# A change to a kernel

A Trainium2 kernel in raw Bass. Each change is traced through the code before it is run; then its result is given, and at the end why.

## The inputs

From the reference program:

~~~python
kernel_name = 'mk_adaln_d1_jaxref_r4_9f3fa3'
~~~

The reference program's inputs, by name, type and shape:

~~~text
L0_attn_x: float32 [1, 4096, 256]
L0_attn_mem: float32 [64, 256]
L0_attn_wq: float32 [256, 256]
L0_attn_wk: float32 [256, 256]
L0_attn_wv: float32 [256, 256]
L0_attn_wo: float32 [256, 256]
L0_attn_w1: float32 [1024, 256]
L0_attn_b1: float32 [1024]
L0_attn_w2: float32 [256, 1024]
L0_attn_b2: float32 [256]
L0_attn_lin1: float32 [256, 256]
L0_attn_lin2: float32 [256, 256]
L0_attn_alpha: float32 []
L0_attn_theta: float32 []
L0_ffn_wg: float32 [64, 256]
L0_ffn_shared_w1: float32 [1536, 256]
L0_ffn_shared_w2: float32 [256, 768]
L0_ffn_expert_w1: float32 [64, 1536, 256]
L0_ffn_expert_w2: float32 [64, 256, 768]
L0_c: float32 [1, 256]
L0_wmod: float32 [256, 1536]
~~~

## The kernel

This version passes the check below. Parts that the changes do not touch are left out, as marked.

~~~python
import math
from contextlib import ExitStack
import concourse.bass as bass
from concourse import mybir
F32 = mybir.dt.float32
F32R = mybir.dt.float32r
BF16 = mybir.dt.bfloat16
I32 = mybir.dt.int32
U32 = mybir.dt.uint32
ALU = mybir.AluOpType
ACT = mybir.ActivationFunctionType
AX = mybir.AxisListType.X
P = 128
D = 256
DC = D // P
HID = 1024
# ... lines 17 to 20 left out
TOKENS = 4096
TILES = TOKENS // P
CH = 512
TPC = CH // P
CHUNKS = TOKENS // CH
# ... lines 26 to 28 left out
FFN = 768
FC = FFN // P
# ... lines 31 to 38 left out
def wait_past(engine, sem, value):
    if isinstance(value, int) and value <= 0:
        return
    engine.wait_ge(sem, value)
# ... lines 43 to 45 left out
def flat(a):
    names = "abcd"[:len(a.shape) - 1]
    return a.rearrange(f"p {' '.join(names)} -> p ({' '.join(names)})")
def mm_split(nc, out, w, x, first, last):
    pairs = ((w[0], x[0]), (w[0], x[1]), (w[1], x[0]))
    for i, (a, b) in enumerate(pairs):
        ins = nc.tensor.matmul(out, a, b, start=first and i == 0, stop=last and i == 2, skip_group_check=True)
    return ins
# ... lines 54 to 79 left out
    def sb(where, name, shape, dt=F32):
        return where.enter_context(nc.sbuf_tensor(name, shape, dt))
# ... lines 82 to 90 left out
        "b2c": sb(inner, "b2c", [P, DC]),
    }
def cut(pair, *at):
    return tuple(t[at] for t in pair)
def memory_stage(nc, T, buf, psum, S):
    with ExitStack() as ctx:
        def sb(name, shape, dt=F32):
            return ctx.enter_context(nc.sbuf_tensor("a_" + name, shape, dt))
        def split(name, shape):
            return sb(name + "_high", shape, F32R), sb(name + "_low", shape, F32R)
        w1T, w2T, mod, ident, b1c, b2c = (buf[k] for k in ("w1T", "w2T", "mod", "ident", "b1c", "b2c"))
# ... lines 102 to 121 left out
        om, dz, zb, sg = (buf["early"][:, p * HID:(p + 1) * HID] for p in range(4))
# ... lines 123 to 131 left out
        xTs = split("xT", [P, DC, P])
# ... lines 133 to 145 left out
        swaT = sb("swaT", [P, DC, P])
# ... lines 147 to 153 left out
        with ExitStack() as at_first:
            raw = [at_first.enter_context(nc.sbuf_tensor(f"a_raw{i}", [P, HID], F32))[:] for i in range(8)]
# ... lines 156 to 164 left out
        def bank(b, n=CH):
            return psum[b][:, 0:n]
# ... lines 167 to 169 left out
        def mm(out, lhsT, rhs, first, last):
            return nc.tensor.matmul(out, lhsT, rhs, start=first, stop=last, skip_group_check=True)
# ... lines 172 to 189 left out
        def _(sp):
# ... lines 191 to 224 left out
            def keep_swaT(n):
                if known(n, 1):
                    sp.wait_ge(S("swaT"), n + 1)
                    sp.dma_start(T["swaT"][bass.ds((n - 1) * P, P), :], flat(swaT[:])).then_inc(S("swaT_out"), 16)
# ... lines 229 to 262 left out
            sp.wait_ge(S("om"), LAST + 1)
# ... lines 264 to 271 left out
        def _(pool):
# ... lines 273 to 303 left out
            pool.iota(slot_id[:, 1:2], pattern=[[0, 1]], base=TOKENS + P, channel_multiplier=1).then_inc(S("slot_id"), 1)
# ... lines 305 to 315 left out
            def body(n, q, pairs):
# ... lines 317 to 325 left out
                pool.tensor_tensor(prob[:], prob[:], prec[:].unsqueeze(2).to_broadcast([P, HEADS, 2 * P]),
                                   ALU.mult).then_inc(S("prob"), 1)
                pool.wait_ge(S("sg"), n + 1)
                if known(n, 1):
                    wait_past(pool, S("hT_mm"), 2 * n)
                    wait_past(pool, S("h_low"), n)
                    pool.tensor_tensor(h[:], zb[:], sg[:], ALU.mult).then_inc(S("h"), 1)
                pool.wait_ge(S("om"), n + 1)
                pool.wait_ge(S("h"), n + 1)
                pool.tensor_tensor(om[:], h[:], om[:], ALU.mult).then_inc(S("h_om"), 1)
                pool.wait_ge(S("h_om"), n + 1)
                wait_past(pool, S("dz"), 2 * n)
                pool.tensor_tensor(gp[:], om[:], sg[:], ALU.add).then_inc(S("gp"), 1)
# ... lines 339 to 354 left out
        def _(act):
            act.wait_ge(S("cond_in"), 16)
            act.activation(cond_s[:], cond[:], ACT.Sigmoid).then_inc(S("cond_s"), 1)
            def weight_high(name, raw, high):
                act.wait_ge(S(name), 16)
                act.copy(high, raw).then_inc(S("w_high"), 1)
            def turned(n):
# ... lines 362 to 364 left out
                act.copy(flat(xT[:]), bank(6, D)).then_inc(S("xT"), 1)
                wait_past(act, S("z_mm"), 2 * n)
                act.copy(flat(xTs[0][:]), bank(6, D)).then_inc(S("xT_high"), 1)
            def normalise(n, p, loads):
                act.wait_ge(S(f"x_in{p}"), loads * 16)
                m = n - 1
                act.activation(psum[6][:, D:2 * D], x_in[p][:], ACT.Identity, scale=rstd[:, bass.ds(m, 1)],
                               bias=offset[:, bass.ds(m, 1)]).then_inc(S("xn"), 1)
            def error_high(m, pm):
                act.wait_ge(S("e"), m + 1)
                wait_past(act, S("dW_mm"), 4 * m - 4 - 4 * pm)
                act.copy(es[pm][0][:], e[:]).then_inc(S("e_high"), 1)
                act.wait_ge(S("eT_mm"), m + 1)
                wait_past(act, S("dh_mm"), 2 * m)
                act.copy(flat(eT[0][:]), bank(2, D)).then_inc(S("eT_high"), 1)
                wait_past(act, S("swaT_out"), (m - 1) * 16)
                act.copy(flat(swaT[:]), psum[2][:, D:2 * D]).then_inc(S("swaT"), 1)
            def dz_high(m, pm):
# ... lines 383 to 386 left out
                elif not known(m, 2):
                    act.wait_ge(S("stats"), CHUNKS)
# ... lines 389 to 392 left out
            def body(n, q, pairs):
# ... lines 394 to 405 left out
                if known(n, 1):
                    act.wait_ge(S("v_mm"), n + 1)
                    wait_past(act, S("o_mm"), n)
                    act.copy(v[:, p, :], bank(1, D)).then_inc(S("v"), 1)
# ... lines 410 to 412 left out
                act.copy(xms[q][0][:], xm[:]).then_inc(S("xm_high"), 1)
# ... lines 414 to 422 left out
                if not known(n, 1):
                    act.wait_ge(S("v_mm"), n + 1)
                    act.copy(v[:, p, :], bank(1, D)).then_inc(S("v"), 1)
# ... lines 426 to 428 left out
                act.activation(om[:], zb[:], ACT.Sigmoid, scale=-1.0).then_inc(S("om"), 1)
# ... lines 430 to 438 left out
                act.copy(flat(probT[:, 2:4, :, :]), bank(2)).then_inc(S("probT_hi"), 1)
                for g in range(2):
                    act.wait_ge(S("hT_mm"), 2 * n + g + 1)
                    wait_past(act, S("pred_mm"), n)
                    act.copy(flat(hT[0][:, 4 * g:4 * g + 4, :]), bank(3 + g)).then_inc(S("hT_high"), 1)
# ... lines 444 to 451 left out
                act.copy(hsp[p][0][:], h[:]).then_inc(S("h_high"), 1)
# ... lines 453 to 455 left out
                act.copy(swa[:], psum[7][:, D:2 * D]).then_inc(S("swa"), 1)
# ... lines 457 to 469 left out
            for g in range(4):
                if g == 2:
                    for k in range(DC):
                        act.wait_ge(S("w1_new"), k + 1)
                        act.copy(w1T[0][:, k, :], dW1T[:, k, :]).then_inc(S("w_high"), 1)
                act.wait_ge(S("w2T_mm"), g + 1)
                act.copy(flat(w2T[0][:, 2 * g:2 * g + 2, :]), bank(g)).then_inc(S("w_high"), 1)
        @block.vector
        def _(dve):
# ... lines 479 to 491 left out
            dve.tensor_tensor(cond_s[:], cond_s[:], cond[:], ALU.mult).then_inc(S("cond_silu"), 1)
# ... lines 493 to 500 left out
            def deviations(call, chunks):
# ... lines 502 to 504 left out
                dve.scalar_tensor_tensor(out=offset[:, cols], in0=moments[:, cols, 0], scalar=-1.0, in1=rstd[:, cols],
                                         op0=ALU.mult, op1=ALU.mult).then_inc(S("offset"), 1)
            def modulate(n):
                dve.wait_ge(S("xn"), n)
                xn = psum[6][:, D:2 * D]
                dve.tensor_tensor(xn, xn, mod[:, 1, :], ALU.mult).then_inc(S("xm_scaled"), 1)
# ... lines 511 to 519 left out
            def error_low(m, pm):
# ... lines 521 to 525 left out
                dve.wait_ge(S("swaT"), m + 1)
                dve.tensor_tensor(flat(eT[1][:]), bank(2, D), flat(eT[0][:]).bitcast(F32), ALU.subtract)\
                   .then_inc(S("eT_low"), 1)
            def grad_z(m):
# ... lines 530 to 533 left out
                for g in range(2):
                    dve.wait_ge(S("dh_mm"), 2 * m + g + 1)
                    dve.tensor_tensor(dz[:, g * CH:(g + 1) * CH], bank((7, 0)[g]), gp[:, g * CH:(g + 1) * CH],
                                      ALU.mult).then_inc(S("dz"), 1)
# ... lines 538 to 549 left out
            def body(n, q, pairs):
# ... lines 551 to 574 left out
                dve.tensor_scalar(npeak[:], peak[:], -1.0, None, ALU.mult).then_inc(S("npeak"), 1)
# ... lines 576 to 578 left out
                for g in range(2):
                    dve.wait_ge(S("z_mm"), 2 * n + g + 1)
                    wait_past(dve, S("h"), n)
                    wait_past(dve, S("om"), n)
# ... lines 583 to 592 left out
                if first:
# ... lines 594 to 597 left out
                    dve.tensor_tensor(h[:], zb[:], sg[:], ALU.mult).then_inc(S("h"), 1)
# ... lines 599 to 656 left out
            dve.tensor_scalar(step[:], theta[:], -1.0, None, ALU.mult).then_inc(S("rates"), 1)
# ... lines 658 to 664 left out
            for k in range(DC):
                dve.wait_ge(S("w2_kept"), k + 1)
                dve.scalar_tensor_tensor(out=dW2[:, k, :], in0=dW2[:, k, :], scalar=step[:, 0:1],
                                         in1=w2_again[k], op0=ALU.mult, op1=ALU.add).then_inc(S("w2_new"), 1)
            gather_dW(LAST + 1, dW1T, (5, 6, 7, 0))
            for k in range(DC):
                dve.wait_ge(S("dW"), 4 * LAST + 6 + 2 * k)
                dve.wait_ge(S("w1_kept"), k + 1)
                dve.scalar_tensor_tensor(out=dW1T[:, k, :], in0=dW1T[:, k, :], scalar=step[:, 0:1],
                                         in1=w1_again[k], op0=ALU.mult, op1=ALU.add).then_inc(S("w1_new"), 1)
            dve.wait_ge(S("db_mm"), 1)
            dve.tensor_scalar(db[:], bank(4, HC + DC), step[:, 0:1], None, ALU.mult).then_inc(S("db"), 1)
# ... lines 677 to 679 left out
            dve.scalar_tensor_tensor(out=b2c[:], in0=b2c[:], scalar=keep[:, 0:1], in1=db[:, HC:HC + DC],
                                     op0=ALU.mult, op1=ALU.add).then_inc(S("b_new"), 1)
# ... lines 682 to 693 left out
        def _(pe):
# ... lines 695 to 738 left out
            def gradient_w1(b, tiles, banks):
                pe.wait_ge(S("xm_low"), b - 1 + len(tiles))
                pe.wait_ge(S("dz_low"), 2 * (b - 1 + len(tiles)))
                for j in range(4):
                    yield j
                    for t, at in enumerate(tiles):
                        ins = mm_split(nc, bank(banks[j]),
                                       cut(xms[at], slice(None), slice((j // 2) * P, (j // 2 + 1) * P)),
                                       cut(dzs[t], slice(None), slice((j % 2) * CH, (j % 2 + 1) * CH)),
# ... lines 748 to 761 left out
            def values(n):
# ... lines 763 to 766 left out
                for k in range(DC):
                    ins = mm_split(nc, bank(1, D), cut(xTs, slice(None), k, slice(None)),
                                   cut(wv, slice(None), k, slice(None)), k == 0, k == DC - 1)
                ins.then_inc(S("v_mm"), 1)
            def hidden_layer(n, g, ks):
                for k in ks:
                    ins = mm_split(nc, bank(5 + g), cut(xTs, slice(None), k, slice(None)),
                                   cut(w1T, slice(None), k, slice(g * CH, (g + 1) * CH)), k == 0, k == DC - 1)
                if ks[-1] == DC - 1:
                    ins.then_inc(S("z_mm"), 1)
            def body(n, q, pairs):
# ... lines 778 to 782 left out
                for j in range(4):
                    for k in range(DC):
                        ins = mm(psum[0][:, j * P:(j + 1) * P], wqk[:, j // 2, k, (j % 2) * P:(j % 2 + 1) * P],
# ... lines 786 to 796 left out
                for c in range(DC):
                    for i, (left, right) in enumerate(((0, 0), (0, 1), (1, 0))):
                        for b in range(2):
                            rows = slice(b * DH, (b + 1) * DH)
                            ins = mm(psum[3 + b][:, c * D:(c + 1) * D], qT[left][rows, c, :], kT[right][rows, c, :, :],
# ... lines 802 to 843 left out
                for c in range(DC):
                    for t in range(2):
                        for b in range(2):
                            hd = 2 * c + b
                            ins = mm(psum[5][b * DH:(b + 1) * DH, c * P:(c + 1) * P],
# ... lines 849 to 853 left out
                for k in range(HC):
# ... lines 855 to 858 left out
                    ins = mm_split(nc, bank(7, D), cut(hT, slice(None), k, slice(None)),
                                   cut(w2T, slice(None), k, slice(None)), k == 0, k == HC - 1)
# ... lines 861 to 864 left out
                for k in range(DC):
                    ins = mm(psum[7][:, D:2 * D], oT[:, k, :], woT[:, k, :], k == 0, k == DC - 1)
# ... lines 867 to 884 left out
            for j in range(HC):
                mm(psum[4][:, j:j + 1], dz_sum[:, j * P:(j + 1) * P], ones[:, 0:1], True, True)
            for j in range(DC):
                ins = mm(psum[4][:, HC + j:HC + j + 1], e_sum[:, j * P:(j + 1) * P], ones[:, 0:1], True, True)
# ... lines 889 to 896 left out
def token_stage(nc, T, buf, psum, S):
    with ExitStack() as ctx:
        def sb(name, shape, dt=F32):
            return ctx.enter_context(nc.sbuf_tensor("b_" + name, shape, dt))
# ... lines 901 to 907 stand in the diff
        before = sb("before", [P, P], BF16)
        every = sb("every", [P, P], BF16)
        slot_base = sb("slot_base", [P, E])
# ... lines 911 to 913 left out
        xTs = split("xT", [P, TPC, D])
        swaT = sb("swaT", [P, TPC, D])
        hidden = buf["early"][:].rearrange("p (j n) -> p j n", j=HC)
        h2 = split("h2", [P, HC, CH])
        om = sb("om", [P, TPC, D])
        g1 = sb("g1", [P, TPC, D])
        g2 = sb("g2", [P, TPC, D])
        x = sb("x", [P, TPC, D])
        x2 = sb("x2", [P, TPC, D])
# ... lines 923 to 926 left out
        hm = sb("hm", [P, TPC, D])
        hT = sb("hT", [P, DC, CH])
        hTs = split("hT", [P, DC, CH])
# ... lines 930 to 946 left out
        def bank(b, n=CH):
            return psum[b][:, 0:n]
        def mm(out, lhsT, rhs, first, last):
            return nc.tensor.matmul(out, lhsT, rhs, start=first, stop=last, skip_group_check=True)
        def wide(a, n):
            return a.unsqueeze(2).to_broadcast([P, TPC, n])
        def rows_of(a):
# ... lines 954 to 961 stand in the diff
        s1_raw, at = [], 0
        for t in (row, buf["last_row"], hT):
            n = min(math.prod(t.shape[1:]), DC * 2 * FFN - at)
            s1_raw.append((slice(at, at + n), flat(t[:])[:, 0:n]))
            at += n
        s2_raw = hidden[:, 0:FC // 2, :].rearrange("p j n -> p (j n)")
        base = g2
        x_rows = T["x"].rearrange("(c t p) d -> p (c t) d", p=P, t=TPC)
        xT_tiles = T["xT"].rearrange("(c t p) d -> p (c t) d", p=P, t=TPC)
        swaT_tiles = T["swaT"].rearrange("(c t p) d -> p (c t) d", p=P, t=TPC)
# ... lines 972 to 978 left out
        def _(sp):
            def tiles(c):
                return bass.ds(c * TPC, TPC)
            def load_xT(c):
# ... lines 983 to 989 stand in the diff
                sp.dma_start(x[:], x_rows[:, tiles(c), :]).then_inc(S("x_in"), 16)
            def store(c):
# ... lines 992 to 1001 stand in the diff
            sp.wait_ge(S("h2_low"), 4)
            sp.dma_start(s2_raw, T["s2T"].rearrange("p k n -> p (k n)")).then_inc(S("s2_in"), 16)
            load_xT(2)
            load_swaT(1)
            load(1)
            with sp.Fori(1, CHUNKS - 2) as c:
                load_xT(c + 2)
                load_swaT(c + 1)
                store(c)
                load(c + 1)
            load_swaT(CHUNKS - 1)
            store(CHUNKS - 2)
            load(CHUNKS - 1)
            store(CHUNKS - 1)
            sp.wait_ge(S("gT_low"), CHUNKS * FC)
            sp.dma_start(buf["early"][:, 0:DC * 2 * FFN], T["e1T"][0].rearrange("p k f -> p (k f)"))\
              .then_inc(S("w1_first"), 16)
            sp.wait_ge(S("row_out"), (CHUNKS - 1) * LIST)
            sp.wait_ge(S("level0"), 16 * TPC)
            sp.dma_start(first_rows(buf), slot_rows(T, 0)).then_inc(S("x_first"), 16)
            sp.wait_ge(S("base_out"), 16 * (CHUNKS - 1))
# ... lines 1023 to 1025 left out
        def _(pool):
# ... lines 1027 to 1030 left out
            pool.affine_select(out=before[:], in_=before[:], compare_op=ALU.is_gt, fill=0.0, base=0,
                               pattern=[[1, P]], channel_multiplier=-1)
            pool.iota(slot_base[:], pattern=[[-CAP, E]], base=E * CAP, channel_multiplier=0,
                      allow_small_or_imprecise_dtypes=True)
            pool.iota(token[:], pattern=[[P, TPC]], base=0, channel_multiplier=1).then_inc(S("route_const"), 1)
            def tokens(c, row):
                if not isinstance(c, int) or c > 1:
# ... lines 1038 to 1051 left out
            with pool.Fori(2, CHUNKS) as c:
                tokens(c, row)
                scatter(c, row, index, range(TOPK), lambda k: S("row_out"))
            tokens(CHUNKS, buf["last_row"])
            scatter(CHUNKS, buf["last_row"], buf["last_index"], range(HELD), lambda k: S(f"level{k}"))
            pool.wait_ge(S("row_out"), (CHUNKS - 1) * LIST)
# ... lines 1058 to 1060 left out
        def _(act):
            def late(c):
                for g in range(2):
                    act.wait_ge(S("hT_mm"), 2 * c - 1 + g)
# ... lines 1065 to 1070 stand in the diff
            def copy_rows(c, hm, row):
                wait_past(act, S("row_out"), (c - 1) * LIST)
                act.copy(row[:, :, 0:D], hm[:]).then_inc(S("row_x"), 1)
            def late_shared(c, banks):
                def high(j):
                    act.wait_ge(S("gT"), (c - 1) * FC + j + 1)
                    act.copy(gTs[0][:, j, :], gT[:, j, :]).then_inc(S("gT_high"), 1)
                for j in range(FC):
                    act.wait_ge(S("sh_mm"), (c - 1) * 2 * FC + 2 * j + 1)
                    wait_past(act, S("gT"), (c - 1) * FC + max(j - 1, 0))
                    act.activation(sil[j % 2], bank(banks[2 * j]), ACT.Silu).then_inc(S("sil"), 1)
                    if j > 0:
                        high(j - 1)
                high(FC - 1)
# ... lines 1085 to 1093 stand in the diff
                        act.activation(hidden[:, j, :], bank(BANK_Z[j]), ACT.Silu, bias=b1c[:, j:j + 1])\
                           .then_inc(S("h2"), 1)
                    if j > 0:
                        act.wait_ge(S("h2"), c * HC + j)
                        wait_past(act, S("om_mm"), 2 * c)
                        act.copy(h2[0][:, j - 1, :], hidden[:, j - 1, :]).then_inc(S("h2_high"), 1)
                if after:
                    late(c)
                if not after:
# ... lines 1103 to 1113 stand in the diff
                        if g == 1:
# ... lines 1115 to 1122 stand in the diff
            act.copy(flat(s2T[0][:]), s2_raw).then_inc(S("s2_high"), 1)
            act.wait_ge(S("s2_low"), 1)
            body(1, True, True)
            with act.Fori(2, CHUNKS - 1) as c:
                body(c, True, True)
            body(CHUNKS - 1, True, False)
            late(CHUNKS)
            act.copy(buf["last_row"][:, :, 0:D], hm_last[:]).then_inc(S("row_x"), 1)
            late_shared(CHUNKS, BANK_END)
        @block.vector
        def _(dve):
            def clamps():
                dve.tensor_scalar(mod[:, 4, :], mod[:, 4, :], 1.0, None, ALU.add)
                clamp = g1
                for j, g in enumerate((2, 5)):
                    dve.scalar_tensor_tensor(out=clamp[:, j, :], in0=mod[:, g, :], scalar=-1.0, in1=mod[:, g, :],
                                             op0=ALU.mult, op1=ALU.max).then_inc(S("clamped"), 1)
                    dve.wait_ge(S("clamped"), 3 * j + 1)
                    dve.tensor_scalar(clamp[:, j, :], clamp[:, j, :], 0.25, None, ALU.max)
                    dve.tensor_scalar(mod[:, g, :], mod[:, g, :], 0.0, 2.0, ALU.is_ge, ALU.mult)\
                       .then_inc(S("clamped"), 1)
                    dve.wait_ge(S("clamped"), 3 * j + 2)
                    dve.scalar_tensor_tensor(out=mod[:, g, :], in0=mod[:, g, :], scalar=-1.0, in1=clamp[:, j, :],
                                             op0=ALU.add, op1=ALU.mult).then_inc(S("clamped"), 1)
                dve.wait_ge(S("clamped"), 6)
            dve.wait_ge(S("route_const"), 1)
            def low(out, raw, high):
                return dve.tensor_tensor(out, raw, high.bitcast(F32), ALU.subtract)
            def x_low(c):
                dve.wait_ge(S("xT_high"), c + 1)
                low(xTs[1][:], xT[:], xTs[0][:]).then_inc(S("xT_low"), 1)
            def h2_low(c):
                for g in range(4):
                    dve.wait_ge(S("h2_high"), c * HC + 2 * g + 2)
                    part = slice(2 * g, 2 * g + 2)
                    low(flat(h2[1][:, part, :]), flat(hidden[:, part, :]), flat(h2[0][:, part, :]))\
                        .then_inc(S("h2_low"), 1)
            def route(c, row):
# ... lines 1161 to 1166 left out
                low(flat(hTs[1][:]), flat(hT[:]), flat(hTs[0][:])).then_inc(S("hT_low"), 1)
# ... lines 1168 to 1172 left out
                dve.tensor_tensor(gate[:], gate[:], wide(grec[:], E), ALU.mult).then_inc(S("gate"), 1)
# ... lines 1174 to 1191 left out
                dve.tensor_tensor(row[:, :, D:D + E], gate[:], wide(wrec[:], E), ALU.mult).then_inc(S("weight"), 1)
            def slots_of(c, index):
# ... lines 1194 to 1201 left out
                dve.scalar_tensor_tensor(out=fits[:], in0=rank[:], scalar=float(CAP), in1=chosen[:],
                                         op0=ALU.is_lt, op1=ALU.mult)
# ... lines 1204 to 1206 left out
                dve.tensor_tensor(slot[:], slot[:], fits[:], ALU.mult).then_inc(S("slot"), 1)
                wait_apart(dve, S("slot"), c, S("passed_dve"))
                for t in range(TPC):
                    ins = dve.max(slot8[:, t, :], slot[:, t, :])
                ins.then_inc(S("slot8"), 1)
                dve.wait_ge(S("slot8"), c)
# ... lines 1213 to 1221 stand in the diff
                dve.tensor_tensor(g1[:], g1[:], g2[:], ALU.add).then_inc(S("merged"), 1)
            def gT_low(c, j):
                dve.wait_ge(S("gT_high"), (c - 1) * FC + j + 1)
                low(gTs[1][:, j, :], gT[:, j, :], gTs[0][:, j, :]).then_inc(S("gT_low"), 1)
            def shared(c, banks):
                for j in range(FC):
                    dve.wait_ge(S("sil"), (c - 1) * FC + j + 1)
                    dve.wait_ge(S("sh_mm"), (c - 1) * 2 * FC + 2 * j + 2)
                    wait_past(dve, S("so_mm"), (c - 1) * 2)
                    dve.tensor_tensor(gT[:, j, :], bank(banks[2 * j + 1]), sil[j % 2], ALU.mult)\
                       .then_inc(S("gT"), 1)
# ... lines 1233 to 1241 stand in the diff
                    dve.tensor_tensor(base[:, 2 * g:2 * g + 2, :], bank(6 + g).rearrange("p (t d) -> p t d", t=2),
                                      mod[:, 5, :].unsqueeze(1).to_broadcast([P, 2, D]), ALU.mult)\
                       .then_inc(S("base_raw"), 1)
                    dve.wait_ge(S("base_raw"), 2 * c - 1 + g)
                    dve.tensor_tensor(base[:, 2 * g:2 * g + 2, :], base[:, 2 * g:2 * g + 2, :],
                                      x2[:, 2 * g:2 * g + 2, :], ALU.add).then_inc(S("base"), 1)
            def residual(c, x2, hm, last):
                dve.wait_ge(S("x_in"), 16 * (c + 1))
                for g in range(2):
                    dve.wait_ge(S("mT_mm"), 2 * c + g + 1)
                    if g == 0 and not last:
                        wait_past(dve, S("base"), 2 * c)
                    dve.tensor_tensor(x2[:, 2 * g:2 * g + 2, :], bank(2 + g).rearrange("p (t d) -> p t d", t=2),
                                      mod[:, 2, :].unsqueeze(1).to_broadcast([P, 2, D]), ALU.mult)\
                       .then_inc(S("x2_raw"), 1)
                dve.wait_ge(S("x2_raw"), 2 * c + 2)
                dve.tensor_tensor(x2[:], x2[:], x[:], ALU.add).then_inc(S("x2"), 1)
                dve.wait_ge(S("x2"), c + 1)
                for t in range(TPC):
                    ins = dve.bn_stats(stats[:, t, :], x2[:, t, :])
# ... lines 1262 to 1271 left out
                for t in range(TPC):
                    ins = dve.tensor_scalar(hm[:, t, :], x2[:, t, :], moments[:, t, 0:1], rstd[:, t:t + 1],
                                            ALU.subtract, ALU.mult)
                ins.then_inc(S("hn"), 1)
                dve.wait_ge(S("hn"), c + 1)
                dve.tensor_tensor(hm[:], hm[:], rows_of(mod[:, 4, :]), ALU.mult).then_inc(S("hscaled"), 1)
# ... lines 1278 to 1283 stand in the diff
                for m in range(DC):
                    dve.wait_ge(S("om_mm"), 2 * c + m + 1)
# ... lines 1286 to 1291 stand in the diff
                    shared(c, BANK_SH)
                elif not after:
                    for i, (cols, raw) in enumerate(s1_raw):
                        dve.wait_ge(S("s1_high"), i + 1)
                        low(s1_flat[1][:, cols], raw, s1_flat[0][:, cols]).then_inc(S("s1_low"), 1)
                merge(c)
                if not after:
                    dve.wait_ge(S("s2_high"), 1)
                    low(flat(s2T[1][:]), s2_raw, flat(s2T[0][:])).then_inc(S("s2_low"), 1)
                if more:
# ... lines 1302 to 1308 stand in the diff
                    shared(c, BANK_SH)
            clamps()
            x_low(0)
            body(0, False, True)
            body(1, True, True)
            with dve.Fori(2, CHUNKS - 1) as c:
                body(c, True, True)
            body(CHUNKS - 1, True, False)
            route(CHUNKS, buf["last_row"])
            base_rows(CHUNKS - 1, CHUNKS, x2)
            slots_of(CHUNKS, buf["last_index"])
            shared(CHUNKS, BANK_END)
            base_rows(CHUNKS, CHUNKS, x2_last, last_base(buf))
        @block.tensor
        def _(pe):
            def turn(out, src):
                return nc.tensor.transpose(out, src, ident[:])
            def turn_rows(c, hm):
                pe.wait_ge(S("hm"), c)
                for g in range(2):
                    for b in range(4):
                        k, t = b // 2, 2 * g + b % 2
                        ins = turn(psum[g][:, b * P:(b + 1) * P], hm[:, t, k * P:(k + 1) * P])
                    ins.then_inc(S("hT_mm"), 1)
            def gates(c):
                pe.wait_ge(S("hT"), 2 * c)
                for t in range(TPC):
                    for k in range(DC):
                        ins = mm(psum[2][:, t * E:(t + 1) * E], hT[:, k, t * P:(t + 1) * P], wgT[:, k, :],
                                 k == 0, k == DC - 1)
                ins.then_inc(S("gate_mm"), 1)
            def ranks(c):
                pe.wait_ge(S("chosen"), c)
                flat = chosen_b[:].rearrange("p t e -> p (t e)")
                mm(psum[1][:, 0:TPC * E], every[:], flat, True, True)
                mm(psum[1][:, D:D + TPC * E], before[:], flat, True, True).then_inc(S("rank_mm"), 1)
            def shared_up(c, banks, step):
                for i in range(2 * FC):
                    j, part = i // 2, i % 2
                    step(i)
                    if i >= 8:
                        pe.wait_ge(S("gT"), (c - 1) * FC + (i - 8) // 2 + 1)
                    col = (FC + j if part == 0 else j) * P
                    for k in range(DC):
                        ins = mm_split(nc, bank(banks[i]), cut(s1T, slice(None), k, slice(col, col + P)),
                                       cut(hTs, slice(None), k, slice(None)), k == 0, k == DC - 1)
                    ins.then_inc(S("sh_mm"), 1)
            def shared_down(c):
                for g in range(2):
                    for t in range(2):
                        for k in range(FC):
                            if g == 0 and t == 0:
                                pe.wait_ge(S("gT_low"), (c - 1) * FC + max(k, 2) + 1)
                            ins = mm_split(nc, psum[6 + g][:, t * D:(t + 1) * D],
                                           cut(gTs, slice(None), k, slice((2 * g + t) * P, (2 * g + t + 1) * P)),
                                           cut(s2T, slice(None), k, slice(None)), k == 0, k == FC - 1)
                    ins.then_inc(S("so_mm"), 1)
            def routed(c):
                pe.wait_ge(S("lg"), c)
                pe.wait_ge(S("hT_low"), c)
            def amid(c, i):
# ... lines 1370 to 1376 stand in the diff
                    pe.wait_ge(S("carry"), c * TPC)
            def after_merge(c, i):
                amid(c, i)
                if i < 2:
                    pe.wait_ge(S("x2_raw"), 2 * c + i + 1)
            def at_end(c, i):
                if i == 0:
                    routed(c)
                if i == 5:
                    pe.wait_ge(S("carry"), c * TPC)
                if i == 6:
# ... lines 1388 to 1394 stand in the diff
                for j in range(HC):
                    if j in (2, 3):
                        wait_past(pe, S("x2_raw"), 2 * c - 3 + j)
                    if j == 6 and after:
                        wait_past(pe, S("base_raw"), 2 * c - 2)
                    for k in range(DC):
                        ins = mm_split(nc, bank(BANK_Z[j]), cut(w1T, slice(None), k, slice(j * P, (j + 1) * P)),
# ... lines 1402 to 1409 stand in the diff
                    turn_rows(c, hm)
                pe.wait_ge(S("h2"), c * HC + 7)
                gate_of_attention(c, 1)
                if after:
                    gates(c)
                pe.wait_ge(S("h2"), c * HC + 5)
                for m in range(DC):
                    for k in range(HC):
                        if m == 0 and k % 2 == 0:
                            pe.wait_ge(S("h2_low"), c * 4 + k // 2 + 1)
                        ins = mm_split(nc, bank(3 + m), cut(w2T, slice(None), k, slice(m * P, (m + 1) * P)),
                                       cut(h2, slice(None), k, slice(None)), k == 0, k == HC - 1)
                    ins.then_inc(S("om_mm"), 1)
# ... lines 1423 to 1431 stand in the diff
                    shared_up(c, BANK_SH, lambda i: amid(c, i))
                    shared_down(c)
                if last:
                    pe.wait_ge(S("lg"), c)
                pe.wait_ge(S("merged"), c + 1)
                for g in range(2):
                    for b in range(4):
                        t, k = 2 * g + b // 2, b % 2
                        ins = turn(psum[2 + g][:, b * P:(b + 1) * P], g1[:, t, k * P:(k + 1) * P])
# ... lines 1441 to 1448 left out
            with pe.Fori(2, CHUNKS - 1) as c:
                body(c, True)
            body(CHUNKS - 1, True, last=True)
            pe.wait_ge(S("gT"), (CHUNKS - 2) * FC + 4)
            turn_rows(CHUNKS, hm_last)
            pe.wait_ge(S("gT"), (CHUNKS - 2) * FC + 5)
            gates(CHUNKS)
            shared_down(CHUNKS - 1)
            ranks(CHUNKS)
            shared_up(CHUNKS, BANK_END, lambda i: at_end(CHUNKS, i))
            shared_down(CHUNKS)
# ... lines 1460 to 1471 left out
def expert_stage(nc, T, buf, psum, S):
    with ExitStack() as ctx:
        def sb(name, shape, dt=F32):
            return ctx.enter_context(nc.sbuf_tensor("c_" + name, shape, dt))
        mod, ident = buf["mod"], buf["ident"]
        w1 = [buf["early"][:, 0:DC * 2 * FFN].rearrange("p (k f) -> p k f", k=DC), sb("w1_1", [P, DC, 2 * FFN])]
        w2 = [sb(f"w2_{p}", [P, FC, D]) for p in range(2)]
        x = [first_rows(buf)] + [sb(f"x{q}", [HALF, 2, ROW])[:] for q in range(1, 4)]
        xT = [sb(f"xT{p}", [P, DC, CAP]) for p in range(2)]
        sil = sb("sil", [P, FC, CAP])
        gT = [sb(f"gT{p}", [P, FC, CAP]) for p in range(2)]
        yT = sb("yT", [P, DC, CAP])
        y = sb("y", [HALF, 2, D])
        H = FC // 2
        Y_BANK = (5, 7)
        def mm(out, lhsT, rhs, first, last):
            return nc.tensor.matmul(out, lhsT, rhs, start=first, stop=last, skip_group_check=True)
        def experts(eng, step, between=None):
            for n in range(4):
                step(n, n, 1, n // 2 + 1)
            if between:
                between()
# ... lines 1494 to 1498 left out
        def _(sp):
# ... lines 1500 to 1503 left out
            def step(n, q, rows_in, weights_in):
                p = q % 2
                wait_past(sp, S("added"), (n - 3) * 32)
                if isinstance(n, int) and n >= HELD:
                    sp.wait_ge(S(f"level{n}"), 16 * TPC)
                if not isinstance(n, int) or n >= 1:
# ... lines 1510 to 1522 left out
        def _(act):
            def y_cols(n):
                for m in range(DC):
                    act.wait_ge(S("y_mm"), n + 1)
                    wait_past(act, S("yR_mm"), n)
                    ins = act.copy(yT[:, m, :], psum[Y_BANK[m]][:, 0:CAP])
                ins.then_inc(S("yT"), 1)
            def step(n, q, rows_in, weights_in):
# ... lines 1531 to 1533 left out
                act.copy(flat(xT[p][:]), psum[0][:, 0:DC * CAP]).then_inc(S("xT"), 1)
                if not isinstance(n, int) or n >= 1:
# ... lines 1536 to 1544 left out
        def _(dve):
            def y_rows(n, q):
                dve.wait_ge(S("yR_mm"), n + 1)
                wait_past(dve, S("added"), n * 32)
                for h in range(2):
                    ins = dve.scalar_tensor_tensor(out=y[:, h, :], in0=psum[6][0:HALF, h * D:(h + 1) * D],
                                                   scalar=x[q][:, h, bass.ds(D + n, 1)], in1=mod[0:HALF, 5, :],
                                                   op0=ALU.mult, op1=ALU.mult)
                ins.then_inc(S("y"), 1)
            def step(n, q, rows_in, weights_in):
                p = q % 2
                for g in range(2):
# ... lines 1557 to 1559 left out
                    dve.tensor_tensor(flat(gT[p][:, g * H:(g + 1) * H, :]), psum[2 + 2 * g][:, 0:H * CAP],
                                      flat(sil[:, g * H:(g + 1) * H, :]), ALU.mult).then_inc(S("gT"), 1)
                if not isinstance(n, int) or n >= 1:
# ... lines 1563 to 1647 left out
def kernel(**inputs):
# ... lines 1649 to 1652 left out
    def split(w):
        k, n = w.shape
        return np.ascontiguousarray(w.reshape(k // P, P, n).transpose(1, 0, 2))
# ... lines 1656 to 1682 left out
    T = {k: nc.dram_tensor("in_" + k, v.shape, mybir.dt.from_np(v.dtype), kind="ExternalInput").ap()
         for k, v in arrays.items()}
    T["out"] = nc.dram_tensor("out_rows", (TOKENS + CAP, D), F32, kind="ExternalOutput").ap()
    T["xT"] = nc.dram_tensor("xT_tiles", (TOKENS, D), F32, kind="Internal").ap()
    T["swaT"] = nc.dram_tensor("swaT_tiles", (TOKENS, D), F32, kind="Internal").ap()
# ... lines 1688 to 1691 left out
~~~

## The check

Each version is built for the chip and then run in the instruction-level simulator with its race detector on. The run must end, and the outputs must be finite and agree with the reference within bounds. A version can fail by a data race, a semaphore race, a deadlock, NaN or inf, wrong values, a read of memory that it has not written, or a refusal by the build. The simulator fills memory that was never written with NaN and refuses most reads of bytes that still belong to an earlier tile.

## Change 1, to the kernel above

~~~diff
--- before.py
+++ after.py
@@ -901,7 +901,7 @@
         def split(name, shape):
             return sb(name + "_high", shape, F32R), sb(name + "_low", shape, F32R)
         w1T, w2T, mod, ident, b1c, b2c = (buf[k] for k in ("w1T", "w2T", "mod", "ident", "b1c", "b2c"))
-        linT = sb("linT", [P, 2, DC, D])
+        linT = split("linT", [P, 2, DC, D])
         wgT = sb("wgT", [P, DC, E])
         s1T = split("s1T", [P, DC, 2 * FFN])
         s2T = split("s2T", [P, FC, D])
@@ -954,8 +954,11 @@
             return a.unsqueeze(1).to_broadcast([P, TPC, D])
         def block_of(a, k):
             return a[:, :, k * P:(k + 1) * P]
+        def by_chunk(a):
+            return flat(a[:]).rearrange("p (t n) -> p t n", t=TPC)
         def by_tile(a):
             return a.rearrange("p (t n) -> p t n", t=TPC)
+        oms, swaTs, lin_raw = xTs, hTs, flat(hm[:])
         gT, sil, gTs = hidden, [hidden[:, FC + p, :] for p in range(2)], h2
         x2_last, hm_last = xT, swaT
         s1_flat = [flat(t[:]) for t in s1T]
@@ -983,7 +986,7 @@
                 wait_past(sp, S("xT_low"), c)
                 sp.dma_start(xT[:], xT_tiles[:, tiles(c), :]).then_inc(S("xT_in"), 16)
             def load_swaT(c):
-                wait_past(sp, S("parts"), c)
+                wait_past(sp, S("swaT_used"), c)
                 sp.dma_start(swaT[:], swaT_tiles[:, tiles(c), :]).then_inc(S("swaT_in"), 16)
             def load(c):
                 wait_past(sp, S("x2"), c)
@@ -992,10 +995,10 @@
                 sp.wait_ge(S("base"), 2 * c)
                 sp.dma_start(out_rows[:, tiles(c - 1), :], base[:]).then_inc(S("base_out"), 16)
             load_xT(0)
+            sp.dma_start(lin_raw, T["linT"].rearrange("p a k n -> p (a k n)")).then_inc(S("lin_in"), 16)
+            load_swaT(0)
             for cols, raw in s1_raw:
                 sp.dma_start(raw, T["s1T"].rearrange("p k n -> p (k n)")[:, cols]).then_inc(S("s1_in"), 16)
-            load_swaT(0)
-            sp.dma_start(linT[:], T["linT"]).then_inc(S("lin_in"), 16)
             sp.dma_start(wgT[:], T["wgT"]).then_inc(S("wg_in"), 16)
             load(0)
             load_xT(1)
@@ -1065,6 +1068,7 @@
                     act.copy(hT[:, :, g * D:(g + 1) * D],
                              bank(g).rearrange("p (k t) -> p k t", k=DC)).then_inc(S("hT"), 1)
                 act.wait_ge(S("hT"), 2 * c)
+                wait_past(act, S("lin_mm"), min(4 * c + 2, 4 * CHUNKS) if isinstance(c, int) else 4 * c + 2)
                 act.copy(flat(hTs[0][:]), flat(hT[:])).then_inc(S("hT_high"), 1)
                 act.wait_ge(S("lg"), c)
                 act.activation(gate[:], lg[:], ACT.Exp).then_inc(S("gate_exp"), 1)
@@ -1085,9 +1089,19 @@
             def x_high(c):
                 act.wait_ge(S("xT_in"), 16 * (c + 1))
                 wait_past(act, S("z_mm"), c * HC)
+                wait_past(act, S("lin_mm"), c * 4)
                 act.copy(xTs[0][:], xT[:]).then_inc(S("xT_high"), 1)
+            def swa_high(c):
+                act.wait_ge(S("swaT_in"), 16 * (c + 1))
+                wait_past(act, S("sh_mm"), c * 2 * FC - 2 * FC)
+                act.copy(flat(swaTs[0][:]), flat(swaT[:])).then_inc(S("swa_high"), 1)
             def body(c, after, more):
                 for j in range(HC + 1):
+                    if not after and j == 2:
+                        act.wait_ge(S("lin_in"), 16)
+                        act.copy(flat(linT[0][:]), lin_raw).then_inc(S("lin_high"), 1)
+                    if not after and j == 4:
+                        swa_high(c)
                     if j < HC:
                         act.wait_ge(S("z_mm"), c * HC + j + 1)
                         wait_past(act, S("so_mm"), 2 * (c - 1))
@@ -1103,11 +1117,14 @@
                     act.wait_ge(S("s1_in"), 16 * len(s1_raw))
                     for cols, raw in s1_raw:
                         act.copy(s1_flat[0][:, cols], raw).then_inc(S("s1_high"), 1)
-                if more:
-                    x_high(c + 1)
                 if after:
                     copy_rows(c, hm, row)
                 for g, (dst, banks) in enumerate(((g1, (5, 6)), (g2, (7, 0)))):
+                    if g == 1:
+                        for m in range(DC):
+                            act.wait_ge(S("om_mm"), 2 * c + m + 1)
+                            act.activation(block_of(oms[0], m), by_tile(bank(3 + m)), ACT.Identity, bias=b2c[:, m:m + 1])\
+                               .then_inc(S("om_high"), 1)
                     for m in range(DC):
                         act.wait_ge(S("lin_mm"), c * 4 + 2 * g + m + 1)
                         wait_past(act, S("mT_mm"), 2 * c)
@@ -1115,8 +1132,12 @@
                             wait_past(act, S("base_out"), (c - 1) * 16)
                         act.activation(block_of(dst, m), by_tile(bank(banks[m])), ACT.Sigmoid)\
                            .then_inc(S("gated"), 1)
+                if more:
+                    x_high(c + 1)
                 if after:
                     late_shared(c, BANK_SH)
+                if more:
+                    swa_high(c + 1)
             x_high(0)
             body(0, False, True)
             act.wait_ge(S("s2_in"), 16)
@@ -1213,9 +1234,12 @@
                 if index is not buf["last_index"]:
                     wait_past(dve, S("row_out"), (c - 1) * LIST)
                 dve.tensor_scalar(index[:], slot8[:], -1.0, float(E * CAP), ALU.mult, ALU.add).then_inc(S("index"), 1)
+            def swa_low(c):
+                dve.wait_ge(S("swa_high"), c + 1)
+                low(flat(swaTs[1][:]), flat(swaT[:]), flat(swaTs[0][:])).then_inc(S("swa_low"), 1)
             def merge(c):
                 dve.wait_ge(S("gated"), 4 * c + 2)
-                dve.tensor_tensor(g1[:], g1[:], swaT[:], ALU.mult)
+                dve.tensor_tensor(g1[:], g1[:], swaT[:], ALU.mult).then_inc(S("swaT_used"), 1)
                 dve.wait_ge(S("gated"), 4 * c + 4)
                 dve.tensor_tensor(g2[:], g2[:], om[:], ALU.mult).then_inc(S("parts"), 1)
                 dve.wait_ge(S("parts"), c + 1)
@@ -1233,9 +1257,11 @@
                     if j > 0:
                         gT_low(c, j - 1)
                 gT_low(c, FC - 1)
-            def base_rows(c, merges, x2, base=base):
+            def base_rows(c, merges, x2, base=base, between=None):
                 dve.wait_ge(S("merged"), merges)
                 for g in range(2):
+                    if g == 1 and between:
+                        between()
                     dve.wait_ge(S("so_mm"), 2 * c - 1 + g)
                     if not isinstance(c, int) or c < CHUNKS:
                         wait_past(dve, S("base_out"), (c - 1) * 16)
@@ -1278,6 +1304,10 @@
                 dve.wait_ge(S("hscaled"), c + 1)
                 dve.tensor_tensor(hm[:], hm[:], rows_of(mod[:, 3, :]), ALU.add).then_inc(S("hm"), 1)
             def body(c, after, more):
+                if not after:
+                    dve.wait_ge(S("lin_high"), 1)
+                    low(flat(linT[1][:]), lin_raw, flat(linT[0][:])).then_inc(S("lin_low"), 1)
+                    swa_low(c)
                 h2_low(c)
                 if after:
                     route(c, row)
@@ -1286,6 +1316,9 @@
                     wait_past(dve, S("parts"), c)
                     dve.tensor_scalar(block_of(om, m), by_tile(bank(3 + m)), b2c[:, m:m + 1], None, ALU.add)\
                        .then_inc(S("om"), 1)
+                    dve.wait_ge(S("om"), 2 * c + m + 1)
+                    dve.wait_ge(S("om_high"), 2 * c + m + 1)
+                    low(block_of(oms[1], m), block_of(om, m), block_of(oms[0], m)).then_inc(S("om_low"), 1)
                 if after:
                     slots_of(c, index)
                 if after and more:
@@ -1302,7 +1335,9 @@
                     x_low(c + 1)
                 if more:
                     if after:
-                        base_rows(c, c + 1, x2)
+                        base_rows(c, c + 1, x2, between=lambda: swa_low(c + 1))
+                    else:
+                        swa_low(c + 1)
                     residual(c, x2, hm, False)
                 else:
                     residual(c, x2_last, hm_last, True)
@@ -1370,7 +1405,7 @@
                 if i == 0:
                     routed(c)
                 if i == 1:
-                    pe.wait_ge(S("om"), 2 * c + 2)
+                    pe.wait_ge(S("om_low"), 2 * c + 2)
                 if i in (3, 4, 5, 6):
                     pe.wait_ge(S("gated"), 4 * c + i - 2)
                 if i == 7:
@@ -1388,7 +1423,8 @@
                     pe.wait_ge(S("base_raw"), 2 * c - 2)
             def gate_of_attention(c, m):
                 for k in range(DC):
-                    ins = mm(bank(5 + m), linT[:, 0, k, m * P:(m + 1) * P], block_of(swaT, k), k == 0, k == DC - 1)
+                    ins = mm_split(nc, bank(5 + m), cut(linT, slice(None), 0, k, slice(m * P, (m + 1) * P)),
+                                   [block_of(by_chunk(a), k) for a in swaTs], k == 0, k == DC - 1)
                 ins.then_inc(S("lin_mm"), 1)
             def body(c, after, last=False):
                 pe.wait_ge(S("xT_low"), c + 1)
@@ -1402,8 +1438,8 @@
                                        [block_of(a, k) for a in xTs], k == 0, k == DC - 1)
                     ins.then_inc(S("z_mm"), 1)
                 if not after:
-                    pe.wait_ge(S("lin_in"), 16)
-                pe.wait_ge(S("swaT_in"), 16 * (c + 1))
+                    pe.wait_ge(S("lin_low"), 1)
+                pe.wait_ge(S("swa_low"), c + 1)
                 pe.wait_ge(S("h2"), c * HC + 6)
                 gate_of_attention(c, 0)
                 if after:
@@ -1423,9 +1459,10 @@
                 if after:
                     ranks(c)
                 for k in range(DC):
-                    pe.wait_ge(S("om"), 2 * c + k + 1)
+                    pe.wait_ge(S("om_low"), 2 * c + k + 1)
                     for m in range(DC):
-                        ins = mm(bank((7, 0)[m]), linT[:, 1, k, m * P:(m + 1) * P], block_of(om, k), k == 0, k == DC - 1)
+                        ins = mm_split(nc, bank((7, 0)[m]), cut(linT, slice(None), 1, k, slice(m * P, (m + 1) * P)),
+                                       [block_of(a, k) for a in oms], k == 0, k == DC - 1)
                         if k == DC - 1:
                             ins.then_inc(S("lin_mm"), 1)
                 if after and not last:
~~~

### Trace

1. Hunks in order.
- `linT` becomes an F32R high/low pair.
- New names: `by_chunk`, `oms = xTs`, `swaTs = hTs`, `lin_raw = flat(hm[:])`.
- `load_swaT` waits on `swaT_used` instead of `parts`.
- SP loads `lin_raw` and `swaT(0)` before the `s1_raw` pieces.
- ACT `late` gains a `lin_mm` wait before writing `hTs[0]`.
- ACT `x_high` gains a `lin_mm` wait. `swa_high` is new, and `body` gains the `lin_high` copy at j=2 and `swa_high(0)` at j=4.
- ACT `x_high(c+1)` moves behind the gate loop. `om_high` is new and reads banks 3 and 4 into `oms[0]`. `swa_high(c + 1)` ends `body`.
- DVE gains `swa_low`, the `swaT_used` increment, `between` in `base_rows`, `lin_low`, `om_low` and the `swa_low` calls.
- PE waits on `om_low`, `lin_low` and `swa_low`. The gate matmuls become `mm_split`.

2. Shapes. `lin_raw` is 4·256 = 1024 elements, and `T["linT"]` flattened is 2·2·256 = 1024. `hTs` is [P, 2, 512], and `by_chunk` views it as [P, 4, 256]. `block_of` then gives [P, 4, 128], which is 512 columns into one bank. `oms` is already [P, 4, 256]. The three products of `mm_split` take F32R on both sides. The extra SBUF is 4096 B per partition; the total cannot be formed because allocations are left out.

3. Is `hm` overwritten while it holds the raw weights? ACT reads it for `lin_high`, and DVE waits `lin_high` ≥ 1 and reads it at the top of body(0). The first write to `hm` is in `residual(0)`, later on DVE. The `s1_raw` pieces use `row`, `last_row` and `hT`, not `hm`. This placement is ordered.

4. Sharing of `xTs` and `oms`. `om_high` for chunk c writes after `om_mm` ≥ 2c+1. Those matmuls follow all the z matmuls of chunk c on PE, whose matmuls complete in program order. `x_high(c+1)` waits `lin_mm` ≥ 4(c+1), the last reader of `oms` in chunk c: for c+1 = 1 that is 4, for 4 it is 16, for 7 it is 28. `x_low` follows `xT_high`. Ordered.

5. Sharing of `hTs` and `swaTs`. `late(c)` waits `lin_mm` ≥ 4c+2: 6 for c=1, 18 for c=4, and min(34, 32) = 32 for c=8, exactly the total of 8·4 increments. `swa_high(2)` waits `sh_mm` ≥ 2·12−12 = 12, which is `shared_up(1)`. `swa_high(7)` waits 72, which is six chunks of 12. `swa_high(1)` waits on nothing there, but ACT has already passed `lin_mm` ≥ 4 of chunk 0. The bytes are protected.

6. Banks 3 and 4. ACT waits `om_mm` ≥ 2c+m+1 and reads `bank(3 + m)` for `om_high`. DVE waits for the same value and reads `bank(3 + m)` for `om`. DVE waits for `om_high` only after its own read, and ACT never waits for `om`. So nothing orders the two reads. The Trainium skill's PSUM page says that two different engines on one bank and quadrant collide even when both only read. Elsewhere this kernel keeps such reads apart: `error_low` waits for `swaT` before reading bank 2. Whether the detector reports two reads is not shown. This is a possible failure, already in chunk 0.

7. Start of chunk 0. SP issues `load_xT(0)`, `lin_raw`, `load_swaT(0)`, the s1 pieces, `wgT`, `load(0)`, then `load_xT(1)`, which waits `xT_low` ≥ 1. `x_low(0)` gives 1. ACT copies `lin_high` at j=2 and runs `swa_high(0)` at j=4 with `swaT_in` ≥ 16. DVE does `lin_low`, `swa_low(0)` and `h2_low(0)`. PE passes `lin_low` ≥ 1 and `swa_low` ≥ 1. This part proceeds, and `h2_low` reaches 4.

8. Middle of chunk 0. PE finishes `om_mm` 1 and 2. ACT produces `om_high` 1 and 2, and DVE gives `om_low` 1 and 2. PE then issues `lin_mm` 3 and 4, and ACT gives `gated` 3 and 4. ACT next runs `x_high(1)`: `xT_in` ≥ 32 comes from `load_xT(1)`, `z_mm` ≥ 8 and `lin_mm` ≥ 4 hold, so `xT_high` becomes 2.

9. End of ACT body(0, False, True). `more` is true, so `swa_high(1)` runs: `act.wait_ge(S("swaT_in"), 16 * (c + 1))` with c=1 needs 32. `load_swaT(0)` gave 16, so the other 16 must come from `load_swaT(1)`. Can SP reach it? After the `s2_raw` DMA, its order is `load_xT(2)`, then `load_swaT(1)`. `load_xT(2)` first executes `wait_past(sp, S("xT_low"), c)` with c=2, so `xT_low` must be 2, meaning `x_low(1)` is complete.

10. Where does DVE run `x_low(1)`? In body(0) after `merge(c)` comes `if not after: dve.wait_ge(S("s2_high"), 1)` and the `s2_low` subtraction, and only then `if more: x_low(c + 1)`. So DVE needs `s2_high` ≥ 1 first. ACT increments `s2_high` in `act.copy(flat(s2T[0][:]), s2_raw)`, which stands after the call `body(0, False, True)`. ACT is still inside that call, at `swa_high(1)`.

11. The cycle is closed. ACT waits `swaT_in` 32, which SP must supply. SP waits `xT_low` 2, which DVE must supply. DVE waits `s2_high` 1, which ACT issues only after its present wait. `xT_low` is incremented only in `x_low`, and its single earlier call gives 1. No left-out line falls between these printed instructions. Before the change ACT left body(0) without waiting for `swaT(1)`, so `s2_high` came in time.

12. Would later chunks run? In chunk c ≥ 1, DVE runs `x_low(c+1)` after `merge(c)` with no s2 wait. SP then passes `load_xT(c+2)` and `load_swaT(c+1)`, and `base_rows` meets `swa_low(c+1)` after `late_shared(c)`. No cycle there; only the first chunk holds one.

13. Weighing. The unordered reads of banks 3 and 4 come earlier in time, but their being reported is uncertain. The three-engine cycle at the end of chunk 0 is certain on every schedule. The expected outcome is that the run stops, with ACT at `swaT_in` 32, SP at `xT_low` 2 and DVE at `s2_high` 1.

Verdict before the run: it deadlocks (chance of passing: 3 in 100).

### Result

The version failed with a data race.

~~~text
PsumBankConflict: PSUM bank conflict (core 0): Activation READ(bank3) and the earlier DVE READ(bank3) both use PSUM bank 3, partitions 0-31, and nothing orders them: the earlier instruction is DVE instruction #1260 and engine Activation is only synchronized with DVE instructions through #1259.
Prior Instruction I-4671 : DVE TensorScalarPtr wait:S[b_om_mm]>=1 out=[dt.float32@b_om_set:[[1024, 128], [256, 4], [1, 128]]] in=[dt.float32@bank3_set:[[512, 128], [1, 512]], dt.float32@b2c_set:[[2, 128], [1, 1]]] op0=AluOpType.add reverse0=False op1=AluOpType.bypass reverse1=False apply_transpose=False is_tensor_scalar_addr=False is_scalar_tensor_tensor=False is_tensor_tensor_scan=False negate_second_output=False  update:S[b_om]++1
Current Instruction I-4166 : ACT Activation wait:S[b_om_mm]>=1 out=[dt.float32r@b_xT_high_set:[[1024, 128], [256, 4], [1, 128]]] in=[dt.float32@bank3_set:[[512, 128], [1, 512]], dt.float32@b2c_set:[[2, 128], [1, 1]], 1, 0] func=ActivationFunctionType.Identity  update:S[b_om_high]++1
~~~

## Trying a fix

Step 6 found this: I-4671 is DVE's `om` read and I-4166 is ACT's `om_high` read, both of bank3 after `b_om_mm` ≥ 1. DVE must wait for `om_high` before reading. Step 11's cycle also needs `load_swaT(1)` ahead of `load_xT(2)`.

~~~diff
--- before.py
+++ after.py
@@ -1005,6 +1005,6 @@
             sp.wait_ge(S("h2_low"), 4)
             sp.dma_start(s2_raw, T["s2T"].rearrange("p k n -> p (k n)")).then_inc(S("s2_in"), 16)
+            load_swaT(1)
             load_xT(2)
-            load_swaT(1)
             load(1)
             with sp.Fori(1, CHUNKS - 2) as c:
@@ -1315,8 +1315,8 @@
                     dve.wait_ge(S("om_mm"), 2 * c + m + 1)
                     wait_past(dve, S("parts"), c)
+                    dve.wait_ge(S("om_high"), 2 * c + m + 1)
                     dve.tensor_scalar(block_of(om, m), by_tile(bank(3 + m)), b2c[:, m:m + 1], None, ALU.add)\
                        .then_inc(S("om"), 1)
                     dve.wait_ge(S("om"), 2 * c + m + 1)
-                    dve.wait_ge(S("om_high"), 2 * c + m + 1)
                     low(block_of(oms[1], m), block_of(om, m), block_of(oms[0], m)).then_inc(S("om_low"), 1)
                 if after:
~~~

Each ACT read of bank 3 or 4 now precedes the DVE read, and `om_low` orders both before PE goes on. `merge(0)` supplies `swaT_used` 1 before DVE waits for `s2_high`, so `swaT_in` reaches 32, ACT leaves body(0), and `xT_low` 2 follows. No new wait, semaphore or byte is added. The remaining risk is a further hazard hidden by the first, in the aliases or in left-out lines. Chance of passing: 84 in 100.

The patched version passed the check.

The run confirms the two edits together: no conflict on banks 3 and 4 is left and the run ends; neither edit was tested alone, and the patched version was not run on a chip. The patch cures the fault and keeps every part of the change. It gives up the overlap of DVE's `om` read with ACT's `om_high` read of the same bank, which had to go. The try says that DVE must wait, but the rule asks only for an order: ACT could instead wait for `om` ≥ 2c+m+1 before its `om_high` read. That form was not run.

## Why change 1 failed

The rule is in the message and in the Trainium skill's PSUM page: two engines may not touch one bank and quadrant at the same time, reads against reads included. A shared wait on the matmul that produced the data orders neither reader against the other. Before the change only DVE read the `om_mm` results out of these banks, so one reader needed no such order.

The first run stopped before the cycle of steps 9 to 11 could show. The rule for that cycle is that a queue must not put a load that another engine needs now behind a wait that depends on that other engine's later work, here ACT's through DVE.

A chip can be harmed by the conflict: the page reports error 1004 and mostly wrong data for colliding readers. Whether these two reads overlap in time on a chip was not run.

The trace in hindsight. Step 6 found the right pair and then weakened it to "Whether the detector reports two reads is not shown" and "a possible failure". Step 13 called its report "uncertain" and ranked it below the cycle, although the reads "come earlier in time". The check lists data races, and the PSUM page names a ScalarE read with a VectorE read as a collision. The missing order follows from the waits alone, so the conflict is there on every schedule. ACT must also pass the `om_high` reads before it can reach `swa_high(1)` at the end of `body(0, False, True)`, so the race is met first.

The cycle of steps 9 to 11 recounts correctly from the printed lines. It was never run by itself, since the conflict stopped the first run and the patched version cured both. There `load_swaT(1)` stands before `load_xT(2)`, so it needs only `swaT_used` ≥ 1 from `merge(0)`. The counts in steps 4 and 5 hold.

To carry over. When a change gives a PSUM result a second reader on another engine, look for waits, direct or through a chain, that order the two accesses to one bank and quadrant; a shared wait on the producing matmul orders neither, and read against read counts. Rank such a pair by where it stands in program order against any later deadlock.
